# A change to a kernel

A Trainium2 kernel in raw Bass. Each change is traced through the code before it is run; then its result is given, and at the end why.

## The inputs

From the reference program:

~~~python
kernel_name = 'mk_conv_preact_d1_conv_nchw256_r4_00f009'
_drawn_inputs = setup_inputs
def setup_inputs(seed: int=0):
    np.random.seed(seed)
    _w = jnp.asarray
    def _rec_inputs():
        import jax
        import jax.numpy as jnp
        _gk = jax.random.key(seed)
        x = -0.0002091 + 1 * jax.random.normal(jax.random.fold_in(_gk, 1), (32, 64, 56, 56), jnp.float32)
        return x
    x = _rec_inputs()
    def _L0_conv_setup():
        import jax, jax.numpy as jnp
        import numpy as np
        BOUND = 1.0
        key = jax.random.key(seed)
        kx, kw = jax.random.split(key)
        x = jax.random.normal(kx, (32, 64, 56, 56), dtype=jnp.float32)
        fan_in = 64 * 3 * 3
        fan_out = 64 * 3 * 3
        std = 2.0 * np.sqrt(2.0 / (fan_in + fan_out))
        W = jax.random.normal(kw, (64, 64, 3, 3), dtype=jnp.float32) * std
        return {'x': x, 'W': W}
    _L0_conv_all = _L0_conv_setup()
    _L0_conv_in = {k: v for k, v in _L0_conv_all.items() if k in ('W',)}
    del _L0_conv_all
    return {'x': x, 'L0_conv_W': _L0_conv_in['W']}
def setup_inputs(seed=0):
    import zlib
    import numpy as np
    out = dict(_drawn_inputs(seed))
    spreads = {}
    factors = {}
    for name, (base, spread) in spreads.items():
        noise = np.random.default_rng([zlib.crc32(name.encode()), seed]).standard_normal(out[name].shape)
        drawn = base * np.exp(spread * noise) if base else spread * noise
        out[name] = jnp.asarray(drawn.astype(out[name].dtype))
    for name, factor in factors.items():
        out[name] = (out[name] * factor).astype(out[name].dtype)
    return out
~~~

## The kernel

This version passes the check below. Lines that stand in the diff are not repeated here, as marked.

~~~python
from contextlib import ExitStack
import concourse.bass as bass
from concourse import mybir
F32 = mybir.dt.float32
F16 = mybir.dt.float16
ALU = mybir.AluOpType
ACT = mybir.ActivationFunctionType
# ... lines 8 to 18 stand in the diff
    assert 2 * C == 128 and CO == C and C // GROUPS == 2 and KH == KW == 3
# ... lines 20 to 52 stand in the diff
        def sb(name, shape, dt):
            return ctx.enter_context(nc.sbuf_tensor(name, shape, dt))
# ... lines 55 to 81 stand in the diff
        ident_step = sem("ident_step")
# ... lines 83 to 443 stand in the diff
            pe.wait_ge(w_step, 2)
            for t in range(TAPS):
                for lanes in (LOW, HIGH):
                    mm = pe.matmul(psum[lanes, t // 8, (t % 8) * CO:(t % 8 + 1) * CO],
                                   w_sign[:, t, :], ident[:], start=True, stop=True)
# ... lines 449 to 487 stand in the diff
    import concourse.bacc as _bacc
    from concourse import mybir as _mybir
    from concourse.bass_utils import run_bass_kernel_spmd as _run
    nc = _bacc.Bacc("TRN2", target_bir_lowering=False, num_devices=1)
    arrays, args = {}, []
    for name in _INS:
        a = _np.ascontiguousarray(inputs[name])
        arrays[f"in_{name}_dram"] = a
        args.append(nc.dram_tensor(f"in_{name}_dram", a.shape, _mybir.dt.from_np(a.dtype), kind="ExternalInput").ap())
    shape = tuple(inputs["x"].shape)
    args.append(nc.dram_tensor("out_0_dram", shape, _mybir.dt.float32, kind="ExternalOutput").ap())
    conv_preact_kernel(nc, *args)
    r = _run(nc, [arrays], core_ids=[0])
    return r.results[0]["out_0_dram"]
~~~

## The check

Each version is built for the chip and then run in the instruction-level simulator with its race detector on. The run must end, and the outputs must be finite and agree with the reference within bounds. A version can fail by a data race, a semaphore race, a deadlock, NaN or inf, wrong values, a read of memory that it has not written, or a refusal by the build. The simulator fills memory that was never written with NaN and refuses most reads of bytes that still belong to an earlier tile.

## Change 1, to the kernel above

~~~diff
--- before.py
+++ after.py
@@ -8,11 +8,11 @@
 GROUPS = 32
 EPS = 1e-5
 SCALE = 2.0 ** 9
-XRING = 4
-ORING = 4
-TRING = 2
+XRING = 8
+HRING = 3
 NRING = 2
-WARM_UP = 25
+AHEAD = 5
+WARM_UP = 24
 def conv_preact_kernel(nc: bass.Bass, x: bass.AP, w: bass.AP, out: bass.AP):
     B, C, H, W = x.shape
     CO, _, KH, KW = w.shape
@@ -20,33 +20,21 @@
     assert (C // GROUPS) * H * W * SCALE ** 2 < 65504.0 ** 2
     PAIRS = B // 2
     HW = H * W
-    BR = 8
+    TAPS = KH * KW
+    BR = 7
     BN = BR * W
     NB = H // BR
-    TAPS = KH * KW
-    GR = [range(0, 2), range(2, 4), range(4, 6), range(6, 7)]
-    NG = len(GR)
-    PARTS = [range(0, 2), range(2, NG)]
-    NP = len(PARTS)
+    assert NB == 8 and BN <= 512
+    CUTS = [0, 15, 29, 43, 56]
+    CHUNKS = list(zip(CUTS[:-1], CUTS[1:]))
+    NC = len(CHUNKS)
+    SN = 8 * W
+    NS = HW // SN
+    PARTS = [range(0, 4), range(4, NS)]
     PARTS0 = [range(0, 2), range(2, 4), range(4, 5), range(5, 6), range(6, 7)]
-    def elements(blocks):
-        return slice(blocks[0] * BN, (blocks[-1] + 1) * BN)
-    def part_of(groups):
-        return slice(GR[groups[0]][0] * BN, (GR[groups[-1]][-1] + 1) * BN)
-    assert BN <= 512 and H % BR == 0 and GR[-1][-1] == PARTS0[-1][-1] == NB - 1
-    assert PAIRS % XRING == 0 and PAIRS > XRING and XRING % TRING == 0 and TRING == NRING
-    assert ORING == XRING
-    FIRST = [(0, 9), (9, 17), (17, 25), (25, 41), (41, 56)]
-    REST = [(0, 14), (14, 28), (28, 42), (42, 56)]
-    NF, NR = len(FIRST), len(REST)
-    POOL_B = [3, 2]
-    EARLY = [NF - 1, 2]
-    def chunks(first):
-        return FIRST if first else REST
-    def chunks_done(pair, c, first):
-        return c + 1 if first else (pair - 1) * NR + NF + c + 1
-    def chunk_of_row(row, first):
-        return next(c for c, (a, b) in enumerate(chunks(first)) if a <= row < b)
+    assert PAIRS % XRING == 0 and (PAIRS - 1) % HRING == 0
+    HI_OF_FIRST = 3
+    LO_OF_FIRST = 2
     x_pairs = x.rearrange("(n b) c h w -> n (b c) (h w)", b=2)
     out_pairs = out.rearrange("(n b) c h w -> n (b c) (h w)", b=2)
     with ExitStack() as ctx:
@@ -55,27 +43,26 @@
         def sem(name):
             return ctx.enter_context(nc.semaphore(name))
         xbuf = sb("xbuf", [128, XRING, HW], F32)
-        obuf = sb("obuf", [128, ORING, HW], F32)
         xnorm = sb("xnorm", [128, NRING, HW], F32)
-        halves = sb("halves", [128, TRING, 2, HW], F16)
+        his = sb("his", [128, HRING, HW], F16)
+        los = sb("los", [128, HRING, HW], F16)
+        moved = sb("moved", [128, 2, BN], F32)
         w_raw = sb("w_raw", [CO, C * TAPS], F32)
         w_pos = sb("w_pos", [CO, C * TAPS], F32)
         w_sign = sb("w_sign", [CO, TAPS, C], F16)
         w_taps = sb("w_taps", [128, TAPS, CO], F16)
         ident = sb("ident", [CO, CO], F16)
-        stats = sb("stats", [128, 2, NB, 6], F32)
-        own = sb("own", [128, 2], F32)
-        other = sb("other", [128, 2], F32)
-        half_mean, neg_mean, half_var, apart, within, var, std, inv, dev = [
-            sb(name, [128, 1], F32) for name in
-            ("half_mean", "neg_mean", "half_var", "apart", "within", "var", "std", "inv", "dev")]
+        stats = sb("stats", [128, 2, 2 * NS, 6], F32)
+        group = sb("group", [128, 2], F32)
+        var, std, inv, dev = [sb(name, [128, 1], F32) for name in ("var", "std", "inv", "dev")]
         coef = sb("coef", [128, XRING, 2], F32)
         zero = sb("zero", [128, 1], F32)
+        small = sb("small", [128, 1], F32)
         warm = sb("warm", [128, 1], F32)
         psum = ctx.enter_context(nc.psum_tensor("psum", [128, 8, 512], F32))
         x0_loaded = [sem(f"x0_loaded{h}") for h in range(len(PARTS0))]
-        loaded = [[sem(f"loaded{s}_{h}") for h in range(NP)] for s in range(XRING)]
-        stored = [[sem(f"stored{s}_{h}") for h in range(NP)] for s in range(ORING)]
+        loaded = [[sem(f"loaded{s}_{h}") for h in range(len(PARTS))] for s in range(XRING)]
+        stored = [[sem(f"stored{s}_{g}") for g in range(2)] for s in range(XRING)]
         last_stored = sem("last_stored")
         w_loaded = sem("w_loaded")
         w_step = sem("w_step")
@@ -83,361 +70,298 @@
         zero_ready = sem("zero_ready")
         w_turned = sem("w_turned")
         w_ready = sem("w_ready")
-        blocks_ready = sem("blocks_ready")
+        stats_ready = sem("stats_ready")
         coef_step = sem("coef_step")
-        var_ready = sem("var_ready")
+        group_ready = sem("group_ready")
         std_ready = sem("std_ready")
         coef_ready = sem("coef_ready")
-        xnorm_early = sem("xnorm_early")
+        xnorm_first = sem("xnorm_first")
         xnorm_ready = sem("xnorm_ready")
+        hi_first = sem("hi_first")
         hi_ready = sem("hi_ready")
-        hi_a_ready = sem("hi_a_ready")
-        lo_a_first = sem("lo_a_first")
-        lo_a_ready = sem("lo_a_ready")
-        lo_b_ready = sem("lo_b_ready")
+        lo_first = sem("lo_first")
+        lo_ready = sem("lo_ready")
         conv_done = sem("conv_done")
-        evacuated = sem("evacuated")
+        straight0 = sem("straight0")
+        evacuated1 = sem("evacuated1")
+        moved_ready = sem("moved_ready")
+        added = sem("added")
+        LOW, HIGH, ALL = slice(0, 64), slice(64, 128), slice(0, 128)
         def rows(t, a, b):
             return t[:, a * W:b * W].rearrange("p (h w) -> p h w", w=W)
-        def half_rows(img, slot, lanes, a, b):
-            return rows(halves[lanes, slot, img, :], a, b)
-        LOW, HIGH, ALL = slice(0, 64), slice(64, 128), slice(0, 128)
-        def loads_done(it, s):
-            return 16 * (it + 1) if s else 16 * it
-        def early_done(pair, c):
-            return sum(EARLY[:pair]) + c + 1
+        def xnorm_done(pair, c):
+            return c - 1 if pair == 0 else 2 + (pair - 1) * NC + c + 1
+        def hi_done(pair, c):
+            return max(c, 1) if pair == 0 else HI_OF_FIRST + (pair - 1) * NC + c + 1
+        def lo_done(pair, c):
+            return c - 1 if pair == 0 else LO_OF_FIRST + (pair - 1) * NC + c + 1
+        def x_blocks(lanes, s, g, odd):
+            half = xbuf[lanes, s, g * 4 * BN:(g + 1) * 4 * BN]
+            return half.rearrange("p (k o m) -> p k o m", k=2, o=2)[:, :, odd, :]
+        def psum_blocks(lanes, g, odd):
+            return psum[lanes, 4 * g + 2 * odd:4 * g + 2 * odd + 2, 0:BN]
+        def bank_of(n):
+            return n // 4 * 4 + n % 2 * 2 + n % 4 // 2
         block = ctx.enter_context(nc.Block())
         @block.sync
         def _(sp):
             sp.dma_start(w_raw[:], w.rearrange("o c h w -> o (c h w)")).then_inc(w_loaded, 16)
-            for h, blocks in enumerate(PARTS0):
-                part = elements(blocks)
+            for h, pieces in enumerate(PARTS0):
+                part = slice(pieces[0] * SN, (pieces[-1] + 1) * SN)
                 sp.dma_start(xbuf[:, 0, part], x_pairs[0][:, part]).then_inc(x0_loaded[h], 16)
-            for s in range(1, XRING):
-                for h, groups in enumerate(PARTS):
-                    part = part_of(groups)
-                    sp.dma_start(xbuf[:, s, part], x_pairs[s][:, part]).then_inc(loaded[s][h], 16)
-            def store(pair, s, groups, done):
-                sp.wait_ge(evacuated, pair * NG + groups[-1] + 1)
-                part = part_of(groups)
-                sp.dma_start(out_pairs[pair][:, part], obuf[:, s, part]).then_inc(done, 16)
-            def store_and_load(pair, it, s, first=False):
-                if not (first and s < 2):
-                    for h in range(NP):
-                        sp.wait_ge(stored[(s - 2) % ORING][h], 16 * (it + 1) if s >= 2 else 16 * it)
-                for h, groups in enumerate(PARTS):
-                    part = part_of(groups)
-                    sp.wait_ge(evacuated, pair * NG + groups[-1] + 1)
-                    sp.dma_start(xbuf[:, s, part], x_pairs[pair + XRING][:, part]).then_inc(loaded[s][h], 16)
-                    store(pair, s, groups, stored[s][h])
+            def load(pair):
+                s = pair % XRING
+                for h, pieces in enumerate(PARTS):
+                    part = slice(pieces[0] * SN, (pieces[-1] + 1) * SN)
+                    if pair >= XRING:
+                        for g in range(2):
+                            sp.wait_ge(stored[s][g], 16 * (pair // XRING))
+                    sp.dma_start(xbuf[:, s, part], x_pairs[pair][:, part]).then_inc(loaded[s][h], 16)
+            def store(pair, g):
+                s = pair % XRING
+                part = slice(g * 4 * BN, (g + 1) * 4 * BN)
+                if g == 0:
+                    sp.wait_ge(straight0, pair + 1)
+                    sp.wait_ge(added, pair + 1)
+                else:
+                    sp.wait_ge(evacuated1, 3 * (pair + 1))
+                sp.dma_start(out_pairs[pair][:, part], xbuf[:, s, part]).then_inc(stored[s][g], 16)
+            for pair in range(1, AHEAD):
+                load(pair)
+            for pair in range(PAIRS - 1):
+                if pair + AHEAD < PAIRS:
+                    load(pair + AHEAD)
+                store(pair, 0)
+                store(pair, 1)
+            last = PAIRS - 1
+            s = last % XRING
+            store(last, 0)
+            def out_blocks(lanes, odd):
+                half = out_pairs[last][lanes, 4 * BN:8 * BN]
+                return half.rearrange("p (k o m) -> p k o m", k=2, o=2)[:, :, odd, :]
+            sp.wait_ge(evacuated1, 3 * last + 1)
+            sp.dma_start(out_blocks(ALL, 0), x_blocks(ALL, s, 1, 0)).then_inc(last_stored, 16)
+            sp.wait_ge(evacuated1, 3 * last + 2)
+            sp.dma_start(out_blocks(LOW, 1), x_blocks(LOW, s, 1, 1)).then_inc(last_stored, 16)
+            sp.wait_ge(evacuated1, 3 * last + 3)
+            sp.dma_start(out_blocks(HIGH, 1), x_blocks(HIGH, s, 1, 1)).then_inc(last_stored, 16)
             for s in range(XRING):
-                store_and_load(s, 0, s, first=True)
-            with sp.Fori(1, PAIRS // XRING - 1) as it:
-                for s in range(XRING):
-                    store_and_load(it * XRING + s, it, s)
-            for s in range(XRING):
-                pair = PAIRS - XRING + s
+                sp.wait_ge(stored[s][0], 16 * (PAIRS // XRING))
                 if s < XRING - 1:
-                    for h, groups in enumerate(PARTS):
-                        store(pair, s, groups, stored[s][h])
-                else:
-                    for g in range(NG):
-                        store(pair, s, [g], last_stored)
-            sp.wait_ge(last_stored, 16 * NG)
-            for s in range(XRING):
-                for h in range(NP):
-                    pairs_stored = PAIRS // XRING - (s == XRING - 1)
-                    sp.wait_ge(stored[s][h], 16 * pairs_stored)
-        def lo_a_done(pair, c, first):
-            return chunks_done(pair, c, first) - 1
+                    sp.wait_ge(stored[s][1], 16 * (PAIRS // XRING))
+            sp.wait_ge(stored[XRING - 1][1], 16 * (PAIRS // XRING - 1))
+            sp.wait_ge(last_stored, 3 * 16)
         @block.gpsimd
         def _(pool):
             nc.gpsimd.memset(ident[:], 0.0).then_inc(ident_step, 1)
             pool.wait_ge(ident_step, 1)
             nc.gpsimd.affine_select(out=ident[:], in_=ident[:], compare_op=ALU.not_equal, fill=1.0,
                                     base=0, pattern=[[-1, CO]], channel_multiplier=1).then_inc(ident_step, 1)
-            def lo_a(pair, slot, c, first=False, early=False):
-                a, b = chunks(first)[c]
-                if early and c < EARLY[pair]:
-                    pool.wait_ge(xnorm_early, early_done(pair, c))
-                pool.wait_ge(hi_ready, chunks_done(pair, c, first))
-                nc.gpsimd.tensor_tensor(half_rows(0, slot, LOW, a, b), rows(xnorm[LOW, slot, :], a, b),
-                                        half_rows(1, slot, LOW, a, b), ALU.subtract).then_inc(lo_a_ready, 1)
-            def lo_b(pair, slot, c, first=False):
-                a, b = chunks(first)[c]
-                pool.wait_ge(lo_a_ready, lo_a_done(pair, c, first))
-                pool.wait_ge(lo_b_ready, chunks_done(pair, c - 1, first))
-                nc.gpsimd.tensor_tensor(half_rows(1, slot, LOW, a, b), rows(xnorm[HIGH, slot, :], a, b),
-                                        half_rows(1, slot, HIGH, a, b), ALU.subtract).then_inc(lo_b_ready, 1)
-            for c in range(1, NF):
-                lo_a(0, 0, c, first=True, early=True)
-                if c >= POOL_B[0]:
-                    lo_b(0, 0, c, first=True)
-            for c in range(NR):
-                lo_a(1, 1, c, early=True)
-                if c >= POOL_B[1]:
-                    lo_b(1, 1, c)
-            with pool.Fori(1, PAIRS // TRING) as it:
-                for s in range(TRING):
-                    for c in range(NR):
-                        lo_a(it * TRING + s, s, c)
+            def lo(pair, c):
+                a, b = CHUNKS[c]
+                pool.wait_ge(hi_ready, hi_done(pair, c))
+                nc.gpsimd.tensor_tensor(rows(los[:, pair % HRING, :], a, b), rows(xnorm[:, pair % NRING, :], a, b),
+                                        rows(his[:, pair % HRING, :], a, b), ALU.subtract).then_inc(lo_ready, 1)
+            def add(pair):
+                s = pair % XRING
+                pool.wait_ge(moved_ready, 2 * (pair + 1))
+                nc.gpsimd.tensor_tensor(x_blocks(ALL, s, 0, 1), moved[:], x_blocks(ALL, s, 0, 1),
+                                        ALU.add).then_inc(added, 1)
+            lo(0, 2)
+            lo(0, 3)
+            for pair in range(1, PAIRS):
+                lo(pair, 0)
+                lo(pair, 1)
+                add(pair - 1)
+                lo(pair, 2)
+                lo(pair, 3)
+            add(PAIRS - 1)
         @block.scalar
         def _(act):
             def deviation(pair):
-                act.wait_ge(var_ready, pair + 1)
-                nc.scalar.activation(std[:], var[:], ACT.Sqrt,
-                                     bias=zero[:]).then_inc(std_ready, 1)
-            def normalise(s, slot, a, b):
-                nc.scalar.activation(xnorm[:, slot, a * W:b * W], xbuf[:, s, a * W:b * W], ACT.Identity,
+                act.wait_ge(group_ready, pair + 1)
+                nc.scalar.activation(std[:], group[:, 1:2], ACT.Sqrt, bias=small[:],
+                                     scale=0.25 / SCALE ** 2).then_inc(std_ready, 1)
+            def normalise(pair, c):
+                a, b = CHUNKS[c]
+                s = pair % XRING
+                if pair >= NRING:
+                    act.wait_ge(lo_ready, lo_done(pair - NRING, NC - 1))
+                nc.scalar.activation(xnorm[:, pair % NRING, a * W:b * W], xbuf[:, s, a * W:b * W], ACT.Identity,
                                      bias=coef[:, s, 1:2], scale=coef[:, s, 0:1]).then_inc(xnorm_ready, 1)
-            def hi(slot, a, b):
-                nc.scalar.copy(half_rows(1, slot, ALL, a, b),
-                               rows(xnorm[:, slot, :], a, b)).then_inc(hi_ready, 1)
-            def hi_a(slot, a, b):
-                nc.scalar.copy(half_rows(0, slot, HIGH, a, b),
-                               rows(xnorm[LOW, slot, :], a, b)).then_inc(hi_a_ready, 1)
-            def hi_from_x(s, a, b):
-                nc.scalar.activation(half_rows(1, s, ALL, a, b), rows(xbuf[:, s, :], a, b), ACT.Identity,
-                                     bias=coef[:, s, 1:2], scale=coef[:, s, 0:1]).then_inc(hi_ready, 1)
-            def hi_a_from_x(s, a, b):
-                nc.scalar.activation(half_rows(0, s, HIGH, a, b), rows(xbuf[LOW, s, :], a, b), ACT.Identity,
-                                     bias=coef[LOW, s, 1:2], scale=coef[LOW, s, 0:1]).then_inc(hi_a_ready, 1)
-            def own_chunks_done(pair, c, first=False):
-                return chunks_done(pair, c, first) - (EARLY[0] if first else sum(EARLY))
-            act.wait_ge(zero_ready, 1)
+            def hi(pair, c):
+                a, b = CHUNKS[c]
+                if pair >= HRING:
+                    act.wait_ge(conv_done, 4 * (pair - HRING + 1))
+                act.wait_ge(xnorm_ready, xnorm_done(pair, c))
+                nc.scalar.copy(his[:, pair % HRING, a * W:b * W],
+                               xnorm[:, pair % NRING, a * W:b * W]).then_inc(hi_ready, 1)
+            def move(pair):
+                act.wait_ge(conv_done, 4 * pair + 2)
+                if pair >= 1:
+                    act.wait_ge(added, pair)
+                nc.scalar.mul(moved[LOW], psum_blocks(HIGH, 0, 1), 1.0 / SCALE).then_inc(moved_ready, 1)
+                nc.scalar.mul(moved[HIGH], psum_blocks(LOW, 0, 1), 1.0 / SCALE).then_inc(moved_ready, 1)
+            act.wait_ge(zero_ready, 2)
             nc.scalar.activation(warm[:], zero[:], ACT.Sqrt, bias=zero[:])
             act.wait_ge(w_turned, 1)
             nc.scalar.copy(w_taps[:, 0:8, :], psum[:, 0, :].rearrange("p (t o) -> p t o", o=CO)).then_inc(w_ready, 1)
             nc.scalar.copy(w_taps[:, 8, :], psum[:, 1, 0:CO]).then_inc(w_ready, 1)
             deviation(0)
             act.wait_ge(coef_ready, 2)
-            for c in range(EARLY[0]):
-                hi_from_x(0, *FIRST[c])
-                if c > 0:
-                    hi_a_from_x(0, *FIRST[c - 1])
-            normalise(0, 0, *FIRST[4])
-            hi_a_from_x(0, *FIRST[3])
-            act.wait_ge(xnorm_ready, own_chunks_done(0, 4, first=True))
-            hi(0, *FIRST[4])
-            hi_a(0, *FIRST[4])
+            a, b = CHUNKS[0]
+            nc.scalar.activation(his[:, 0, a * W:b * W], xbuf[:, 0, a * W:b * W], ACT.Identity,
+                                 bias=coef[:, 0, 1:2], scale=coef[:, 0, 0:1]).then_inc(hi_ready, 1)
+            normalise(0, 2)
+            normalise(0, 3)
+            hi(0, 2)
+            hi(0, 3)
             deviation(1)
-            act.wait_ge(coef_ready, 2 * 2)
-            hi_from_x(1, *REST[0])
-            normalise(1, 1, *REST[2])
-            hi_from_x(1, *REST[1])
-            hi_a_from_x(1, *REST[0])
-            act.wait_ge(xnorm_ready, own_chunks_done(1, 2))
-            hi(1, *REST[2])
-            hi_a_from_x(1, *REST[1])
-            normalise(1, 1, *REST[3])
-            hi_a(1, *REST[2])
-            act.wait_ge(xnorm_ready, own_chunks_done(1, 3))
-            hi(1, *REST[3])
-            hi_a(1, *REST[3])
-            def pair_after(pair, s, slot, back):
-                deviation(pair)
+            for pair in range(1, PAIRS):
                 act.wait_ge(coef_ready, 2 * (pair + 1))
-                act.wait_ge(lo_b_ready, back)
-                normalise(s, slot, *REST[0])
-                normalise(s, slot, *REST[1])
-                act.wait_ge(conv_done, (pair - TRING + 1) * NB)
-                for c in range(NR):
-                    act.wait_ge(xnorm_ready, own_chunks_done(pair, c))
-                    hi(slot, *REST[c])
-                    if c > 0:
-                        hi_a(slot, *REST[c - 1])
-                    if c + 2 < NR:
-                        normalise(s, slot, *REST[c + 2])
-                hi_a(slot, *REST[NR - 1])
-            pair_after(2, 2, 0, NF)
-            pair_after(3, 3, 1, chunks_done(1, NR - 1, False))
-            with act.Fori(1, PAIRS // XRING) as it:
-                for s in range(XRING):
-                    pair = it * XRING + s
-                    pair_after(pair, s, s % TRING, chunks_done(pair - NRING, NR - 1, False))
+                normalise(pair, 0)
+                normalise(pair, 1)
+                hi(pair, 0)
+                normalise(pair, 2)
+                hi(pair, 1)
+                move(pair - 1)
+                hi(pair, 2)
+                normalise(pair, 3)
+                if pair + 1 < PAIRS:
+                    deviation(pair + 1)
+                hi(pair, 3)
+            move(PAIRS - 1)
         @block.vector
         def _(dve):
             nc.vector.memset(zero[:], 0.0).then_inc(zero_ready, 1)
+            nc.vector.memset(small[:], EPS * 0.25 / SCALE ** 2).then_inc(zero_ready, 1)
             dve.wait_ge(w_loaded, 16)
             nc.vector.tensor_scalar(w_pos[:], w_raw[:], 0.0, -1.0, ALU.is_gt, ALU.add).then_inc(w_step, 1)
             dve.wait_ge(w_step, 1)
             nc.vector.scalar_tensor_tensor(w_sign[:], w_raw[:].rearrange("o (c t) -> o t c", t=TAPS), 0.0,
                                            w_pos[:].rearrange("o (c t) -> o t c", t=TAPS),
                                            ALU.is_ge, ALU.add).then_inc(w_step, 1)
-            def block_stats(s, blocks):
-                for n in blocks:
-                    nc.vector.bn_stats(stats[:, s % 2, n, :], xbuf[:, s, n * BN:(n + 1) * BN]).then_inc(blocks_ready, 1)
-            STEPS = 9
-            QUARTER = 0.25 / SCALE ** 2
-            def wait_blocks(pair):
-                dve.wait_ge(blocks_ready, (pair + 1) * NB)
-            def aggregate(s):
-                nc.vector.bn_aggr(own[:], stats[:, s % 2]).then_inc(coef_step, 1)
+            STEPS = 4
+            def piece_stats(pair, n):
+                s = pair % XRING
+                for h, pieces in enumerate(PARTS):
+                    if pair and n == pieces[0]:
+                        dve.wait_ge(loaded[s][h], 16 * (pair // XRING + (s > 0)))
+                nc.vector.bn_stats(stats[:, pair % 2, n, :], xbuf[:, s, n * SN:(n + 1) * SN]).then_inc(stats_ready, 1)
             def swap(pair):
+                dve.wait_ge(stats_ready, (pair + 1) * NS)
+                nc.vector.stream_shuffle(stats[:, pair % 2, NS:2 * NS, :], stats[:, pair % 2, 0:NS, :],
+                                         [i ^ 1 for i in range(32)]).then_inc(coef_step, 1)
+            def aggregate(pair):
                 dve.wait_ge(coef_step, pair * STEPS + 1)
-                nc.vector.tensor_scalar(half_mean[:], own[:, 0:1], -0.5, None, ALU.mult).then_inc(coef_step, 1)
-                nc.vector.stream_shuffle(other[:], own[:], [i ^ 1 for i in range(32)]).then_inc(coef_step, 1)
-                nc.vector.tensor_scalar(half_var[:], own[:, 1:2], 0.5 * QUARTER, EPS * QUARTER,
+                nc.vector.bn_aggr(group[:], stats[:, pair % 2]).then_inc(group_ready, 1)
+            def variance(pair):
+                dve.wait_ge(group_ready, pair + 1)
+                nc.vector.tensor_scalar(var[:], group[:, 1:2], 0.25 / SCALE ** 2, EPS * 0.25 / SCALE ** 2,
                                         ALU.mult, ALU.add).then_inc(coef_step, 1)
-            def combine(pair):
-                dve.wait_ge(coef_step, pair * STEPS + 4)
-                nc.vector.tensor_scalar(apart[:], own[:, 0:1], other[:, 0:1], 0.5 * QUARTER ** 0.5,
-                                        ALU.subtract, ALU.mult).then_inc(coef_step, 1)
-                nc.vector.tensor_scalar(within[:], other[:, 1:2], 0.5 * QUARTER, half_var[:],
-                                        ALU.mult, ALU.add).then_inc(coef_step, 1)
-                nc.vector.tensor_scalar(neg_mean[:], other[:, 0:1], -0.5, half_mean[:],
-                                        ALU.mult, ALU.add).then_inc(coef_step, 1)
-            def variance(pair):
-                dve.wait_ge(coef_step, pair * STEPS + 7)
-                nc.vector.tensor_scalar(var[:], apart[:], apart[:], within[:],
-                                        ALU.mult, ALU.add).then_inc(var_ready, 1)
             def inverse(pair):
                 dve.wait_ge(std_ready, pair + 1)
                 nc.vector.reciprocal(inv[:], std[:]).then_inc(coef_step, 1)
             def newton(pair):
-                dve.wait_ge(coef_step, pair * STEPS + 8)
+                dve.wait_ge(coef_step, pair * STEPS + 3)
                 nc.vector.tensor_scalar(dev[:], var[:], inv[:], std[:], ALU.mult, ALU.add).then_inc(coef_step, 1)
-            def scale(pair, s):
-                dve.wait_ge(coef_step, pair * STEPS + 9)
-                nc.vector.reciprocal(coef[:, s, 0:1], dev[:]).then_inc(coef_ready, 1)
-            def bias(pair, s):
+            def scale(pair):
+                dve.wait_ge(coef_step, pair * STEPS + 4)
+                nc.vector.reciprocal(coef[:, pair % XRING, 0:1], dev[:]).then_inc(coef_ready, 1)
+            def bias(pair):
                 dve.wait_ge(coef_ready, 2 * pair + 1)
-                nc.vector.tensor_scalar(coef[:, s, 1:2], neg_mean[:], coef[:, s, 0:1], None,
-                                        ALU.mult).then_inc(coef_ready, 1)
-            def normalise(s, c):
-                a, b = chunks(s == 0)[c]
-                dve.wait_ge(coef_ready, 2 * (s + 1))
-                nc.vector.tensor_scalar(xnorm[:, s, a * W:b * W], xbuf[:, s, a * W:b * W],
-                                        coef[:, s, 0:1], coef[:, s, 1:2],
-                                        ALU.mult, ALU.add).then_inc(xnorm_early, 1)
-            def lo_a_of_first():
-                a, b = FIRST[0]
-                dve.wait_ge(xnorm_early, 1)
-                dve.wait_ge(hi_ready, 1)
-                nc.vector.tensor_tensor(half_rows(0, 0, LOW, a, b), rows(xnorm[LOW, 0, :], a, b),
-                                        half_rows(1, 0, LOW, a, b), ALU.subtract).then_inc(lo_a_first, 1)
-            def lo_b(pair, slot, some, first=False):
-                a, b = chunks(first)[some[0]][0], chunks(first)[some[-1]][1]
-                dve.wait_ge(hi_ready, chunks_done(pair, some[-1], first))
-                if first and some[0] == 0:
-                    dve.wait_ge(lo_a_first, 1)
+                nc.vector.tensor_scalar(coef[:, pair % XRING, 1:2], group[:, 0:1], coef[:, pair % XRING, 0:1], -1.0,
+                                        ALU.mult, ALU.mult).then_inc(coef_ready, 1)
+            def normalise_first(c):
+                a, b = CHUNKS[c]
+                nc.vector.tensor_scalar(xnorm[:, 0, a * W:b * W], xbuf[:, 0, a * W:b * W],
+                                        coef[:, 0, 0:1], coef[:, 0, 1:2], ALU.mult, ALU.add).then_inc(xnorm_first, 1)
+            def hi_of_first(c):
+                a, b = CHUNKS[c]
+                nc.vector.tensor_scalar(his[:, 0, a * W:b * W], xbuf[:, 0, a * W:b * W],
+                                        coef[:, 0, 0:1], coef[:, 0, 1:2], ALU.mult, ALU.add).then_inc(hi_first, 1)
+            def lo_of_first(c):
+                a, b = CHUNKS[c]
+                dve.wait_ge(xnorm_first, c + 1)
+                if c == 0:
+                    dve.wait_ge(hi_ready, hi_done(0, 0))
                 else:
-                    dve.wait_ge(lo_a_ready, lo_a_done(pair, some[-1], first))
-                nc.vector.tensor_tensor(half_rows(1, slot, LOW, a, b), rows(xnorm[HIGH, slot, :], a, b),
-                                        half_rows(1, slot, HIGH, a, b), ALU.subtract).then_inc(lo_b_ready, len(some))
-            def evacuate(pair, s, g):
-                b0, n = GR[g][0], len(GR[g])
-                dve.wait_ge(conv_done, pair * NB + b0 + n)
-                x_part = xbuf[:, s, b0 * BN:(b0 + n) * BN].rearrange("p (n m) -> p n m", m=BN)
-                out_part = obuf[:, s, b0 * BN:(b0 + n) * BN].rearrange("p (n m) -> p n m", m=BN)
-                nc.vector.scalar_tensor_tensor(out_part, psum[:, b0:b0 + n, 0:BN], 1.0 / SCALE, x_part,
-                                               ALU.mult, ALU.add).then_inc(evacuated, 1)
-            def stats_of(it, s, blocks):
-                for n in blocks:
-                    for h, groups in enumerate(PARTS):
-                        if n == GR[groups[0]][0]:
-                            dve.wait_ge(loaded[s][h], loads_done(it, s))
-                    block_stats(s, [n])
-            for h, blocks in enumerate(PARTS0):
+                    dve.wait_ge(hi_first, 1)
+                nc.vector.tensor_tensor(rows(los[:, 0, :], a, b), rows(xnorm[:, 0, :], a, b),
+                                        rows(his[:, 0, :], a, b), ALU.subtract).then_inc(lo_first, 1)
+            def evacuate(pair, g, lanes, of, odd, done):
+                xs = x_blocks(lanes, pair % XRING, g, odd)
+                nc.vector.scalar_tensor_tensor(xs, psum_blocks(of, g, odd), 1.0 / SCALE, xs,
+                                               ALU.mult, ALU.add).then_inc(done, 1)
+            def evacuate0(pair):
+                dve.wait_ge(conv_done, 4 * pair + 2)
+                evacuate(pair, 0, ALL, ALL, 0, straight0)
+            def evacuate1(pair, k):
+                dve.wait_ge(conv_done, 4 * pair + 4)
+                lanes, of, odd = [(ALL, ALL, 0), (LOW, HIGH, 1), (HIGH, LOW, 1)][k]
+                evacuate(pair, 1, lanes, of, odd, evacuated1)
+            for h, pieces in enumerate(PARTS0):
                 dve.wait_ge(x0_loaded[h], 16)
-                block_stats(0, blocks)
-            wait_blocks(0)
+                for n in pieces:
+                    piece_stats(0, n)
+            swap(0)
             aggregate(0)
-            swap(0)
-            combine(0)
             variance(0)
             inverse(0)
             newton(0)
-            scale(0, 0)
-            bias(0, 0)
-            normalise(0, 0)
-            normalise(0, 1)
-            lo_a_of_first()
-            lo_b(0, 0, [0], first=True)
-            normalise(0, 2)
-            normalise(0, 3)
-            lo_b(0, 0, [1], first=True)
-            stats_of(0, 1, [0, 1])
-            lo_b(0, 0, [2], first=True)
-            stats_of(0, 1, [2, 3, 4, 5, 6])
-            wait_blocks(1)
+            scale(0)
+            bias(0)
+            dve.wait_ge(coef_ready, 2)
+            normalise_first(0)
+            hi_of_first(1)
+            normalise_first(1)
+            lo_of_first(0)
+            lo_of_first(1)
+            for n in range(NS):
+                piece_stats(1, n)
+            swap(1)
             aggregate(1)
-            swap(1)
-            combine(1)
+            piece_stats(2, 0)
             variance(1)
-            stats_of(0, 2, [0])
             inverse(1)
+            piece_stats(2, 1)
             newton(1)
-            stats_of(0, 2, [1])
-            scale(1, 1)
-            bias(1, 1)
-            for c in range(EARLY[1]):
-                normalise(1, c)
-            stats_of(0, 2, [2])
-            evacuate(0, 0, 0)
-            stats_of(0, 2, [3])
-            lo_b(1, 1, [0])
-            stats_of(0, 2, [4])
-            lo_b(1, 1, [1])
-            stats_of(0, 2, [5, 6])
-            wait_blocks(2)
-            aggregate(2)
-            evacuate(0, 0, 1)
-            swap(2)
-            combine(2)
-            variance(2)
-            stats_of(0, 3, [0])
-            inverse(2)
-            newton(2)
-            scale(2, 2)
-            bias(2, 2)
-            evacuate(0, 0, 2)
-            stats_of(0, 3, [1, 2])
-            evacuate(0, 0, 3)
-            stats_of(0, 3, [3, 4, 5, 6])
-            def pair_step(it, s, lo, coefs, blocks):
-                pair = it * XRING + s
-                slot1, slot2, slot3 = (s + 1) % TRING, (s + 2) % XRING, (s + 3) % XRING
-                turn3 = it + (s + 3) // XRING
-                def next_lo(c):
-                    if lo:
-                        lo_b(pair + 1, slot1, [c])
-                def after_next(step, *args):
-                    if coefs:
-                        step(*args)
-                def third(*some):
-                    if blocks:
-                        stats_of(turn3, slot3, some)
-                if not blocks:
-                    for h in range(NP):
-                        dve.wait_ge(stored[s][h], 16 * it)
-                after_next(wait_blocks, pair + 2)
-                evacuate(pair, s, 0)
-                after_next(aggregate, slot2)
-                next_lo(0)
-                after_next(swap, pair + 2)
-                third(0)
-                after_next(combine, pair + 2)
-                next_lo(1)
-                after_next(variance, pair + 2)
-                third(1)
-                evacuate(pair, s, 1)
-                after_next(inverse, pair + 2)
-                third(2)
-                after_next(newton, pair + 2)
-                next_lo(2)
-                after_next(scale, pair + 2, slot2)
-                next_lo(3)
-                after_next(bias, pair + 2, slot2)
-                evacuate(pair, s, 2)
-                third(3)
-                evacuate(pair, s, 3)
-                third(4, 5, 6)
-            with dve.Fori(0, PAIRS // XRING - 1) as it:
-                for p in range(1, XRING + 1):
-                    pair_step(it + p // XRING, p % XRING, True, True, True)
-            for s in range(1, XRING):
-                pair_step(PAIRS // XRING - 1, s, s + 1 < XRING, s + 2 < XRING, False)
+            scale(1)
+            bias(1)
+            evacuate0(0)
+            for n in range(2, NS):
+                piece_stats(2, n)
+            for pair in range(1, PAIRS):
+                nxt = pair + 1 < PAIRS
+                after = pair + 2 < PAIRS
+                if nxt:
+                    swap(pair + 1)
+                evacuate1(pair - 1, 0)
+                if nxt:
+                    aggregate(pair + 1)
+                evacuate1(pair - 1, 1)
+                if nxt:
+                    variance(pair + 1)
+                evacuate1(pair - 1, 2)
+                if after:
+                    piece_stats(pair + 2, 0)
+                if nxt:
+                    inverse(pair + 1)
+                if after:
+                    piece_stats(pair + 2, 1)
+                if nxt:
+                    newton(pair + 1)
+                    scale(pair + 1)
+                    bias(pair + 1)
+                if after:
+                    for n in range(2, 5):
+                        piece_stats(pair + 2, n)
+                evacuate0(pair)
+                if after:
+                    for n in range(5, NS):
+                        piece_stats(pair + 2, n)
+            for k in range(3):
+                evacuate1(PAIRS - 1, k)
         @block.tensor
         def _(pe):
             pe.wait_ge(ident_step, 2)
@@ -449,39 +373,60 @@
             mm.then_inc(w_turned, 1)
             pe.wait_ge(w_ready, 2)
             for _ in range(WARM_UP):
-                for cols in (LOW, HIGH):
-                    pe.matmul(psum[cols, 7, 0:7 * CO], w_taps[:, 0, :],
-                              w_taps[:, 0:7, :].rearrange("p t o -> p (t o)"), start=True, stop=True)
-            ORDER = sorted(range(TAPS), key=lambda t: (abs(t // KW - 1), abs(t % KW - 1)))
-            def convolve(pair, slot, first=False, banks_used=True):
-                for n in range(NB):
-                    last_row = min((n + 1) * BR, H - 1)
-                    c = chunk_of_row(last_row, first)
-                    if n == 0 or c != chunk_of_row(min(n * BR, H - 1), first):
-                        pe.wait_ge(hi_a_ready, chunks_done(pair, c, first))
-                        if first and c == 0:
-                            pe.wait_ge(lo_a_first, 1)
+                for lanes, cols, bank in ((LOW, LOW, 4), (HIGH, HIGH, 5), (LOW, HIGH, 6), (HIGH, LOW, 7)):
+                    pe.matmul(psum[cols, bank, 0:BN], w_taps[lanes, 0, :],
+                              w_taps[lanes, 0:7, 0:56].rearrange("p t o -> p t o"), start=True, stop=True)
+            ORDER = sorted(range(TAPS), key=lambda t: (abs(t // KW - 1) + abs(t % KW - 1), t))
+            def products(slot, half, g, k, t, start, stop):
+                dy, dx = t // KW - 1, t % KW - 1
+                left, right = max(0, -dx), min(W, W - dx)
+                first = 4 * g + 2 * k
+                other = 4 * g + 2 - 2 * k
+                for lanes, cols, n in ((LOW, LOW, first), (HIGH, HIGH, other),
+                                       (LOW, HIGH, first + 1), (HIGH, LOW, other + 1)):
+                    a, b = max(n * BR, -dy), min((n + 1) * BR, H - dy)
+                    outs = psum[cols, bank_of(n), 0:BN].rearrange("p (h w) -> p h w", w=W)
+                    mm = pe.matmul(outs[:, a - n * BR:b - n * BR, left:right], w_taps[lanes, t, :],
+                                   rows(half[lanes, slot, :], a + dy, b + dy)[:, :, left + dx:right + dx],
+                                   start=start, stop=stop)
+                return mm
+            def phase(slot, g, k):
+                for i, t in enumerate(ORDER):
+                    products(slot, his, g, k, t, i == 0, False)
+            def phase_lo(slot, g, k):
+                for i, t in enumerate(reversed(ORDER)):
+                    mm = products(slot, los, g, k, t, False, i == TAPS - 1)
+                mm.then_inc(conv_done, 1)
+            for g in range(2):
+                if g == 0:
+                    pe.wait_ge(hi_ready, hi_done(0, 0))
+                    pe.wait_ge(hi_first, 1)
+                else:
+                    pe.wait_ge(hi_ready, hi_done(0, 3))
+                for k in range(2):
+                    phase(0, g, k)
+                    if k == 0 and g == 0:
+                        pe.wait_ge(lo_first, 2)
+                    elif k == 0:
+                        pe.wait_ge(lo_ready, lo_done(0, 3))
+                    phase_lo(0, g, k)
+            with pe.Fori(0, (PAIRS - 1) // HRING) as it:
+                for j in range(HRING):
+                    pair = it * HRING + (1 + j)
+                    for g in range(2):
+                        pe.wait_ge(hi_ready, pair * NC + (HI_OF_FIRST - NC + 2 * g + 2))
+                        if g == 0:
+                            pe.wait_ge(straight0, pair)
+                            pe.wait_ge(moved_ready, pair * 2)
                         else:
-                            pe.wait_ge(lo_a_ready, lo_a_done(pair, c, first))
-                        pe.wait_ge(lo_b_ready, chunks_done(pair, c, first))
-                    if banks_used and n in [g[0] for g in GR]:
-                        g = [g[0] for g in GR].index(n)
-                        pe.wait_ge(evacuated, (pair - 1) * NG + g + 1)
-                    for k, t in enumerate(ORDER):
-                        dy, dx = t // KW - 1, t % KW - 1
-                        a, b = max(n * BR, -dy), min((n + 1) * BR, H - dy)
-                        left, right = max(0, -dx), min(W, W - dx)
-                        for img, cols in enumerate((LOW, HIGH)):
-                            outs = psum[cols, n, 0:BN].rearrange("p (h w) -> p h w", w=W)
-                            mm = pe.matmul(outs[:, a - n * BR:b - n * BR, left:right], w_taps[:, t, :],
-                                           half_rows(img, slot, ALL, a + dy, b + dy)[:, :, left + dx:right + dx],
-                                           start=(k == 0), stop=(k == TAPS - 1))
-                    mm.then_inc(conv_done, 1)
-            convolve(0, 0, first=True, banks_used=False)
-            convolve(1, 1)
-            with pe.Fori(1, PAIRS // TRING) as it:
-                for s in range(TRING):
-                    convolve(it * TRING + s, s)
+                            pe.wait_ge(evacuated1, pair * 3)
+                        pe.nop(nofuse=True)
+                        for k in range(2):
+                            phase((1 + j) % HRING, g, k)
+                            if k == 0:
+                                pe.wait_ge(lo_ready, pair * NC + (LO_OF_FIRST - NC + 2 * g + 2))
+                                pe.nop(nofuse=True)
+                            phase_lo((1 + j) % HRING, g, k)
 _INS = ["x", "L0_conv_W"]
 def kernel(**inputs):
     import numpy as _np
~~~

### Trace

1. Hunks in order.
- Constants: `XRING` 8, `HRING` 3, `AHEAD` 5; `ORING` and `TRING` go.
- Geometry: `BR` 7, `BN` 392, 8 blocks, `CUTS` [0,15,29,43,56], `SN` 448, `NS` 7.
- Buffers: `obuf` and `halves` go; `his`, `los`, `moved`, `group`, `small` come; `stats` has 14 entries per slot.
- Semaphores: `straight0`, `evacuated1`, `moved_ready`, `added`, `hi_first`, `lo_first`, `xnorm_first`, `group_ready`.
- Queues: SP stores from `xbuf`; Pool does `lo` and `add`; ACT does `normalise`, `hi`, `move`; DVE does statistics and evacuation; PE uses 64x64 tiles with bank map `bank_of`.

2. Space. `xbuf` 100352 bytes, `xnorm` 25088, `his` and `los` 18816 each, `moved` 3136, weights about 7000, `stats` 672: roughly 174 KB per partition, well under the limit. PAIRS = 16, so 16 % 8 = 0 and 15 % 3 = 0.

3. Is the tiling correct? For g=0, k=0: `first`=0, `other`=2. (LOW,LOW) n=0 bank 0; (HIGH,HIGH) n=2 bank 1; (LOW,HIGH) n=1 bank 2; (HIGH,LOW) n=3 bank 3. For k=1: LOW,LOW n=2 bank 1; HIGH,HIGH n=0 bank 0; LOW,HIGH n=3 bank 3; HIGH,LOW n=1 bank 2. Even blocks land straight, odd ones swapped; `psum_blocks` takes banks 4g+2·odd and the next, giving blocks (0,2) or (1,3), which is what `x_blocks` selects with k and o.

4. Do row tiles collide? Within one tap the four banks differ. At the k=0 to k=1 change, bank 1 passes from the HIGH rows to the LOW rows, but on other column quadrants; the Trainium skill's PSUM page reports the collision of row tiles for one bank × quadrant. No same-quadrant pair arises.

5. Written bits. The first tap is t=4, full block, `start=True`; it clears only its 64 columns' two quadrants of the bank. The other half of bank 0 starts in k=1, in other quadrants, so no partial sum is lost. The last `los` tap is t=4 again with `stop`. The clearing rule in the skill's PSUM page covers this.

6. PE counts. Pair 0, g=0 needs rows 0..28: chunks 0 and 1. `hi_done(0,0)`=1, `hi_first`≥1, `lo_first`≥2 cover both. g=1 needs `hi_ready`≥3 and `lo_ready`≥2; ACT makes three his increments (chunks 0, 2, 3), Pool two. Pair 1: hi 4+1=5=`hi_done(1,1)`, lo 4=`lo_done(1,1)`; g=1 wants 7 and 6. Pair 15: hi 63, lo 62, equal to `hi_done(15,3)` and `lo_done(15,3)`. Slot `(1 + j) % HRING` equals pair % 3.

7. Can PE overwrite a bank still being read? g=0 waits `straight0`≥pair and `moved_ready`≥2·pair; g=1 waits `evacuated1`≥3·pair. Those are every reader of banks 0..3 and 4..7. ACT `move` reads banks 2,3 while DVE `evacuate0` reads 0,1, so these two share no bank. The warm-up uses banks 4..7 while no other engine touches them; the weight copies from banks 0,1 precede via `pe.wait_ge(w_ready, 2)`.

8. Evacuation now writes `xbuf` in place: are readers of x finished? `evacuate0` waits `conv_done`≥4p+2, which PE reaches only after hi and lo of chunks 0 and 1, rows 0..28; blocks 0..3 are rows 0..27. `normalise(p,0)` and `(p,1)` precede `hi` through `xnorm_ready`. `evacuate1` waits 4p+4, after chunk 3. `add` follows `moved_ready`, behind conv 4p+2. For pair 0 the DVE readers of chunk 1 stand behind `lo_first` and `hi_first`, which PE awaited. Pieces read by `piece_stats` are behind `stats_ready` and the coefficients. The operand `xs` is both input and output at identical addresses.

9. Slots. `xnorm`: pair 2 waits `lo_done(0,3)`=2, Pool only; the DVE `lo_of_first` reads of chunks 0,1 are ordered because ACT ran `move(0)` (conv_done≥2, after `lo_first`) earlier. `his`: pair 3 waits `conv_done`≥4, pair 0 entirely read; the Pool reads of that slot precede it through `lo_ready`. `los`: Pool's `lo` waits a `hi_ready` issued behind that same wait. `moved`: `move(p)` waits `added`≥p.

10. Statistics. `swap` waits 7·(pair+1) pieces; `coef_step` has four increments per pair (swap, variance, inverse, newton): waits at 4p+1, 4p+3, 4p+4. `aggregate(p+1)` overwrites `group` after `inverse(p)` waited `std_ready`, so ACT has read it; `bias(p)` reads it before `swap(p+1)`, whose `coef_step` increment `aggregate(p+1)` waits for. `deviation(p+1)` rewrites `std` after `group_ready`, behind coef_step 4(p+1)+1, hence after newton(p). `stats` slot of pair p+2 is written after `aggregate(p)` and its followers. Values: std = 0.5σ/S, var·inv + std = σ/S, reciprocal S/σ, bias −mean·coef. Correct, and all fourteen entries have equal counts.

11. Loads and stores. `loaded` for pair 8, s=0: 16·1, with pair 0 on `x0_loaded`; pair 9: 32. `load(8)` at SP iteration 3 waits `stored[0][g]`≥16, issued at iteration 0. Final: `stored[7][1]`≥16 since pair 15 uses `last_stored`, three DMAs, 48. `evacuated1` 46, 47, 48 match the DVE order.

12. Deadlock? SP iteration p waits `added`≥p+1; Pool does that after lo(p+1,1), needing coefficients of p+1, which DVE forms in iteration p from loads already issued. `inverse(p+1)` needs `deviation(p+1)` at the end of ACT iteration p, after `move(p-1)`, which needs conv 4(p-1)+2 and `added`≥p-1. PE pair p-1 g=0 needs only hi/lo(p-1) and evacuations of p-2, earlier in all queues. `deviation(p+1)` needs `aggregate(p+1)`, behind only `evacuate1(p-1,0)`, needing conv 4p of PE; that needs lo(p-1,3), and Pool's `add(p-2)` before it needs `move(p-2)` from ACT iteration p-1. No cycle. At the end: move(15) waits `added`≥15 from Pool iteration 15, then add(15).

13. Operand legality. `scalar_tensor_tensor` with PSUM HIGH and SBUF LOW has one SBUF and one PSUM input; the VectorE page's quadrant hazard concerns two SBUF inputs. Pool touches only SBUF. Remaining doubts: the warm-up's 2-D output of 392 against a [64,7,56] moving operand, equal counts, and `pe.nop(nofuse=True)`. The Trainium skill does not say how the builder treats either. `stream_shuffle` of 42 contiguous elements stays within a quadrant.

14. Weighing. No fault was found. The riskiest new access is the in-place write to `xbuf`, closed by `dve.wait_ge(conv_done, 4 * pair + 2)` with chunk end 29 above row 27. The residual risk is a builder refusal over the warm-up shape or the mixed partition starts. The forecast is a pass.

Verdict before the run: it passes the check (chance of passing: 85 in 100).

### Result

The version passed the check. It also gave the right result on a Trainium2 chip.

## Why change 1 passed

A near version failed with a data race:

~~~text
PsumBankConflict: PSUM bank conflict (core 0): PE WRITE(psum) and the earlier PE WRITE(psum) both use PSUM bank 5, partitions 64-95, and nothing orders them: the earlier instruction is PE instruction #112 and engine PE is only synchronized with PE instructions through #18. PSUM collision: two Tensor Engine matmuls from different row tiles (stationary operands at SBUF partitions 0 and 64, tiling mode 64x64) write the same PSUM bank quadrant (partitions 64-127 and 64-127) without ordering. The PE array runs different row tiles of one tiling mode concurrently; on trn2 this is NRT error 1004 (PSUM_COLLISION) at 4 or more fp32 columns per matmul and silently wrong sums at 1-2 columns.
[cut]
~~~

From that version to this one:

~~~diff
--- before.py
+++ after.py
@@ -374,5 +374,5 @@
             pe.wait_ge(w_ready, 2)
             for _ in range(WARM_UP):
-                for lanes, cols, bank in ((LOW, LOW, 4), (LOW, HIGH, 5), (HIGH, LOW, 6), (HIGH, HIGH, 7)):
+                for lanes, cols, bank in ((LOW, LOW, 4), (HIGH, HIGH, 5), (LOW, HIGH, 6), (HIGH, LOW, 7)):
                     pe.matmul(psum[cols, bank, 0:BN], w_taps[lanes, 0, :],
                               w_taps[lanes, 0:7, 0:56].rearrange("p t o -> p t o"), start=True, stop=True)
~~~

It could most easily break where PE meets its own warm-up. After `pe.wait_ge(w_ready, 2)` nothing PE waits on depends on a warm-up matmul, so these writes and pair 0's first g=1 writes stay unordered for the checker. The rule, from the message and the PSUM page: two row tiles of one tiling mode may not write one bank quadrant unordered.

`bank_of` gives g=1, k=0 the map LOW,LOW to bank 4; HIGH,HIGH to 5; LOW,HIGH to 6; HIGH,LOW to 7. With k=1, banks 4 and 5 remain straight and 6 and 7 crossed. The tuple `((LOW, LOW, 4), (HIGH, HIGH, 5), (LOW, HIGH, 6), (HIGH, LOW, 7))` repeats that map, so each quadrant of banks 4 to 7 meets one row tile only.

The near version sent `(LOW, HIGH, 5)`: rows 0, bank 5, partitions 64-127. The convolution's HIGH,HIGH block 6 writes there from rows 64, the message's conflict. Counting 18 weight matmuls and then four per trip, #112 is likely the last trip's `(LOW, HIGH, 5)`. "Synchronized … through #18" fits the last weight matmul, which carries `w_turned`; the later write is likely the first HIGH,HIGH matmul of g=1. The weight matmuls, also from rows 0 into both column halves of banks 0 and 1, are ordered through `w_turned` and `w_ready`.

The trace in hindsight. The pass was forecast, but the deciding risk was closed only in part. Step 4 compared row tiles between k=0 and k=1, correctly, without the warm-up. Its "No same-quadrant pair arises" is false over the kernel: the weight matmuls write HIGH columns of banks 0 and 1 from rows 0, and HIGH,HIGH blocks later write there from rows 64. `w_ready`, cited in step 7, orders that pair. Step 7 cleared the warm-up because "no other engine touches them", which leaves out PE against itself; the tuple's match with `bank_of` is what closes it. Step 14 named the in-place `xbuf` write as riskiest; the near run points at the warm-up. The recounted values in steps 2, 3, 6 and 8 to 12 hold. The result settles step 13's doubts over the warm-up shape and the nop.

To carry over. When a change packs matmuls into row tiles, list for each PSUM bank and quadrant which row tile writes it, warm-up and weight matmuls included, and demand a wait that covers the earlier write, or an explicit drain, wherever the row tile changes within one tiling mode.
